# A change to a kernel

A Trainium2 kernel in raw Bass. Each change is traced through the code before it is run; then its result is given, and at the end why.

## The inputs

From the reference program:

~~~python
kernel_name = 'mk_decoder_postln_d2_seqx_r8_c4d401'
~~~

The reference program's inputs, by name, type and shape:

~~~text
x: float32 [16, 128, 128]
ctx_1024: float32 [16, 128, 128]
L0_attn_past_states: float32 [2, 1, 256, 128]
L0_attn_Wq: float32 [128, 128]
L0_attn_bq: float32 [128]
L0_attn_Wk: float32 [128, 128]
L0_attn_bk: float32 [128]
L0_attn_Wv: float32 [128, 128]
L0_attn_bv: float32 [128]
L0_attn_Wo: float32 [128, 128]
L0_attn_bo: float32 [128]
L0_attn_Wrq: float32 [128, 128]
L0_attn_brq: float32 [128]
L0_attn_Wrk: float32 [128, 128]
L0_attn_brk: float32 [128]
L0_attn_Wrv: float32 [128, 128]
L0_attn_brv: float32 [128]
L0_attn_Wg: float32 [256, 128]
L0_attn_bg: float32 [128]
L0_xattn_Wq: float32 [128, 128]
L0_xattn_bq: float32 [128]
L0_xattn_Wk: float32 [128, 128]
L0_xattn_bk: float32 [128]
L0_xattn_Wv: float32 [128, 128]
L0_xattn_bv: float32 [128]
L0_xattn_Wo: float32 [128, 128]
L0_xattn_bo: float32 [128]
L0_ffn_centroids: float32 [16, 128]
L0_ffn_expert_biases: float32 [16]
L0_ffn_Wr: float32 [16, 128, 128]
L0_ffn_br: float32 [16, 128]
L0_ffn_Ws: float32 [2, 128, 128]
L0_ffn_bs: float32 [2, 128]
L1_attn_g: float32 [1]
L1_attn_uv_w: float32 [640, 128]
L1_attn_gamma: float32 [2, 128]
L1_attn_beta: float32 [2, 128]
L1_attn_w_rel: float32 [255]
L1_attn_o_w: float32 [128, 256]
L1_attn_res_scale: float32 [128]
L1_xattn_Wq: float32 [128, 128]
L1_xattn_Wk: float32 [128, 128]
L1_xattn_Wv: float32 [128, 128]
L1_ffn_Wg: float32 [8, 128]
L1_ffn_ln_scale: float32 [8, 128]
L1_ffn_ln_bias: float32 [8, 128]
L1_ffn_W1: float32 [8, 128, 32]
L1_ffn_b1: float32 [8, 32]
L1_ffn_W2: float32 [8, 32, 128]
L1_ffn_b2: float32 [8, 128]
~~~

## The kernel

This version passes the check below. Parts that the changes do not touch are left out, as marked.

~~~python
from contextlib import ExitStack
import numpy as np
import concourse.bass as bass
from concourse import mybir
F32 = mybir.dt.float32
BF16 = mybir.dt.bfloat16
ALU = mybir.AluOpType
ACT = mybir.ActivationFunctionType
AX_X = mybir.AxisListType.X
P = 128
B = 16
NH, HD = 16, 8
# ... lines 13 to 19 left out
NE = 16
# ... lines 21 to 25 left out
def has(i, back):
    return not isinstance(i, int) or i >= back
def cap(v, most=B):
    return min(v, most) if isinstance(v, int) else v
def pipelined(eng, stages, count=B):
    deepest = max(lag for lag, _ in stages)
    peel = deepest + 2 + deepest % 2
    def step(n, parity):
        for lag, stage in stages:
            i = n - lag
            if not isinstance(i, int) or 0 <= i < count:
                stage(i, (parity - lag) % 2)
    for n in range(min(peel, count)):
        step(n, n)
    if peel < count:
        with eng.Fori(peel // 2, count // 2) as half:
            step(half * 2, 0)
            step(half * 2 + 1, 1)
    for n in range(count, count + deepest):
        step(n, n)
# ... lines 46 to 65 left out
    def after(self, name, count):
        return self[name], self.counted[name] + count
class Chip:
    pass
def declare(nc, ctx):
# ... lines 71 to 149 left out
    c.rest = sb("rest", [P, 2, 2 * P])
# ... lines 151 to 201 left out
    c.probs1_T = late([P, 2, P])
    c.small = late([P, 2, 4])
    c.choice = late([P, 3 * 8])
    c.mask = sb("mask", [P, 2, P], BF16)
    c.mask_T = late([P, 2, P], BF16)
    c.hid = late([P, 2, 2, P])
    c.masked = late([P, 2, 2, P])
    c.banks = ctx.enter_context(nc.psum_tensor("banks", [P, 8, 512], F32))
    c.misc = c.banks[:, 0, :]
    c.ctx_bank = c.banks[:, 1, :]
    c.max_banks = [c.banks[:, 2, :], c.banks[:, 3, :]]
    c.score_banks = [c.banks[:, 4, :], c.banks[:, 5, :]]
    c.score_pairs = [c.banks[:, 4:6, :].rearrange("p a b -> p (a b)"), c.banks[:, 6:8, :].rearrange("p a b -> p (a b)")]
    c.turn_bank = c.banks[:, 6, :]
    c.proj_bank = c.banks[:, 7, :]
    c.sem = s = Signals(lambda name: ctx.enter_context(nc.semaphore(name)))
    s.own("load_", "past self rest")
    s.own("set_", "memset bias")
    s.own("past_", "proj k v hi rest mid lo turned kt")
    s.own("self_", "x0 x1")
    s.own("cross_", "x0 x1")
    s.own("one_", "kv0 kv1")
    s.own("rq_", "hi rest mid lo turned qt")
    s.own("rec_", "maxprod max negmax max_turned max_rows score exp pv ctx o_turned recip norm ctx_sum "
                  "ctx_turned ctx_t out_pair gate_prod tanh gate diff mixed mix out_turned y stats")
    s.own("prep_", "a b c d")
    s.own("tables_", "gau")
    s.own("store_", "norm out")
    s.share([
        ("self_", "proj qk v hi rest mid lo q_turned k_turned qt kt maxprod*4 max*4 max_turned max_rows score*4 exp*4 "
                  "pv*4 ctx o_turned recip norm ctx_turned ctx_t out out_T keep rq_proj rq"),
        ("cross_", "proj qk v hi rest mid lo q_turned k_turned qt kt maxprod*4 max*4 max_turned max_rows score*4 "
                   "exp*4 pv*4 ctx o_turned recip norm ctx_turned ctx_t out out_T keep x_norm x_turned x_t stats"),
        ("moe_", "x_norm keep x_turned x_t logits_prod logits gate=%d shifted=1 exp=1 gates_turned=2 gates_t=2 "
                 "gate_rows*4 scaled*4 prod*4 out_t=4 out_turned=4 out=4 stats=4" % GATE_STEPS),
        ("gau_", "x_norm keep x_turned x_t proj base silu turn turn2 half rope qk biased kernel av h out_prod "
                 "out stats"),
        ("one_", "x_norm keep x_turned x_t proj qkv score max bias probs recip turned probs_t pv out stats"),
        ("top_", "x_norm keep x_turned x_t logits_prod logits choice*4 mask turned mask_t rows hidden gelu masked "
                 "out_prod out stats"),
    ])
    s.share([("ln%d_" % n, "var=7 std=1 rstd=1 scale2=1 aux=7 aux_std=1" if n == 3 else
              "var=7 std=1 rstd=1 scale2=1 aux=6 aux_std=1" if n == 5 else
              "var=7 std=1 rstd=1 scale2=0 aux=0 aux_std=0") for n in range(1, 7)])
    return c
Q_HI, Q_MID, Q_LO = slice(2, 5), slice(1, 6, 4), slice(0, 1)
K_HI, K_MID, K_LO = slice(0, 3), slice(3, 6, 2), slice(4, 5)
def slots(parts, which):
    return parts.rearrange("p j (s w) -> p j s w", s=SLOTS)[:, :, which, :]
def spread(x, n):
    return x.rearrange("p (j w) -> p j w", j=NJ).unsqueeze(2).broadcast_to([P, NJ, n, 2 * HD])
def pairs(x):
    return x.rearrange("p (j w) -> p j w", j=NJ)
def one_slot(parts, which):
    return parts.rearrange("p j (s w) -> p j s w", s=SLOTS)[:, :, which, :]
def lags(ph):
    return (1, 2, 3, 4) if ph == "cross_" else (0, 1, 2, 3)
def attention_pe(c, pe, ph):
    nc, s = c.nc, c.sem
    cross = ph == "cross_"
    A, Bs, C, D = lags(ph)
    misc_read = "out" if cross else "rq"
    def project(i, u):
        pe.wait_ge(*s.after(ph + "x%d" % u, (i - u) * 8 + 16))
        if cross:
            pe.wait_ge(*s.after(ph + "x_t", i + 1))
            nc.tensor.matmul(c.proj_bank[:, P:3 * P], c.kv_T[:, u, :], c.w_xkv[:, :], start=True, stop=True)
            nc.tensor.matmul(c.proj_bank[:, 0:P], c.x_T[:, u, :], c.w_xq[:, :],
                             start=True, stop=True).then_inc(s[ph + "proj"], 1)
            return
        if has(i, 1):
            pe.wait_ge(*s.after(ph + "v", i))
        nc.tensor.matmul(c.proj_bank[:, 0:3 * P], c.x_T[:, u, :], c.w_qkv[:, :],
                         start=True, stop=True).then_inc(s[ph + "proj"], 1)
    def turn_x(i, u):
        pe.wait_ge(*s.after(ph + "x_norm", i + 1))
        if has(i, 1):
            pe.wait_ge(*s.after(ph + "v", i))
        nc.tensor.transpose(c.proj_bank[:, 3 * P:4 * P], c.x_n[:, u, :], c.ident_f[:, :]).then_inc(s[ph + "x_turned"], 1)
    def turn_q(i, u):
# ... lines 282 to 289 stand in the diff
        last.then_inc(s[ph + "q_turned"], 1)
    def turn_k(i, u):
        pe.wait_ge(*s.after(ph + "qt", i + 1))
        for j in range(NJ):
            last = nc.tensor.transpose(c.turn_bank.bitcast(BF16)[0:ROWS, j * P:(j + 1) * P],
                                       c.parts[:, u, 1, j, :], c.ident_b[:, :])
        last.then_inc(s[ph + "k_turned"], 1)
    def max_scores(k):
        def stage(i, u):
            if k == 0:
                pe.wait_ge(*s.after(ph + "qt", i + 1))
                pe.wait_ge(*s.after(ph + "kt", i + 1))
            if k >= 2 or has(i, 1):
                pe.wait_ge(*s.after(ph + "max", i * 4 + (k - 1)))
            for j in (2 * k, 2 * k + 1):
                last = nc.tensor.matmul(c.max_banks[k % 2][:, (j % 2) * PAIR:(j % 2 + 1) * PAIR],
                                        c.QT[0:ROWS, u, j, :], c.KT[0:ROWS, u, 2 * j:2 * j + 2, :],
                                        start=True, stop=True)
            last.then_inc(s[ph + "maxprod"], 1)
        return stage
    def turn_max(i, u):
        pe.wait_ge(*s.after(ph + "max", i * 4 + 4))
        if has(i, 2):
            pe.wait_ge(*s.after(ph + misc_read, i - 1))
        nc.tensor.transpose(c.misc.bitcast(BF16)[ROWS:P, 0:P], c.negmax[:, u, :], c.ident_b[:, :])\
            .then_inc(s[ph + "max_turned"], 1)
    def scores(k):
        def stage(i, u):
            if k == 0:
                pe.wait_ge(*s.after(ph + "max_rows", i + 1))
            if k >= 2 or has(i, 1):
                pe.wait_ge(*s.after(ph + "exp", i * 4 + (k - 1)))
            for q in range(4):
                h = 4 * k + q
                last = nc.tensor.matmul(c.score_banks[k % 2][:, q * P:(q + 1) * P], c.KT[:, u, h, :],
                                        c.QT[:, u, h // 2, :], start=True, stop=True)
            last.then_inc(s[ph + "score"], 1)
        return stage
    def values(k):
        def stage(i, u):
            pe.wait_ge(*s.after(ph + "exp", i * 4 + k + 1))
            if k == 0 and has(i, 1):
                pe.wait_ge(*s.after(ph + "ctx", i))
            for q in range(4):
                last = nc.tensor.matmul(c.ctx_bank[HV * q:HV * (q + 1), k * P:(k + 1) * P],
                                        c.V[:, u, 4 * k + q, :], c.probs[:, k, q * P:(q + 1) * P],
                                        start=True, stop=True)
            last.then_inc(s[ph + "pv"], 1)
        return stage
    def turn_ctx(i, u):
        pe.wait_ge(*s.after(ph + "ctx", i + 1))
        pe.wait_ge(*s.after(ph + "max_rows", cap(i + 2)))
        if has(i, 1):
            pe.wait_ge(*s.after(ph + misc_read, i))
        for g in range(4):
            last = nc.tensor.transpose(c.misc[:, g * P:(g + 1) * P], c.o_T[:, u, g * P:(g + 1) * P],
                                       c.ident_f[:, :])
        last.then_inc(s[ph + "o_turned"], 1)
    def turn_norm(i, u):
        pe.wait_ge(*s.after(ph + "norm", i + 1))
        nc.tensor.transpose(c.misc[:, 0:P], c.ctx[:, u, :], c.ident_f[:, :]).then_inc(s[ph + "ctx_turned"], 1)
    def project_out(i, u):
        pe.wait_ge(*s.after(ph + "ctx_t", i + 1))
        if cross:
            nc.tensor.matmul(c.misc[:, 0:P], c.ctx_T[:, u, :], c.w_xo[:, :],
                             start=True, stop=True).then_inc(s[ph + "out_T"], 1)
            return
        nc.tensor.matmul(c.misc[:, 0:P], c.w_o[:, :], c.ctx_T[:, u, :],
                         start=True, stop=True).then_inc(s[ph + "out_T"], 1)
    def project_rq(i, u):
        pe.wait_ge(*s.after(ph + "out", i + 1))
        nc.tensor.matmul(c.misc[:, 0:P], c.out_Ts[:, u, :], c.w_rq[:, :],
# ... lines 362 to 376 stand in the diff
    A, Bs, C, D = lags(ph)
    def high(i, u):
        act.wait_ge(*s.after(ph + "qk", i + 1))
        if has(i, 2):
            act.wait_ge(*s.after(ph + "k_turned", i - 1))
        nc.scalar.copy(slots(c.parts[:, u, 0], Q_HI), spread(c.qk[:, u, 0:P], 3))
        nc.scalar.copy(slots(c.parts[:, u, 1], K_HI), spread(c.qk[:, u, P:2 * P], 3)).then_inc(s[ph + "hi"], 1)
    def middle(i, u):
        act.wait_ge(*s.after(ph + "rest", i + 1))
        nc.scalar.copy(slots(c.parts[:, u, 0], Q_MID), spread(c.rest[:, u, 0:P], 2))
        nc.scalar.copy(slots(c.parts[:, u, 1], K_MID), spread(c.rest[:, u, P:2 * P], 2)).then_inc(s[ph + "mid"], 1)
    def exp(k):
        def stage(i, u):
            act.wait_ge(*s.after(ph + "score", i * 4 + k + 1))
            if has(i, 1):
                act.wait_ge(*s.after(ph + "pv", i * 4 + (k - 3)))
            nc.scalar.activation(c.probs[:, k, 0:4 * P], c.score_banks[k % 2], ACT.Exp,
                                 scale=HEAD_SCALE).then_inc(s[ph + "exp"], 1)
        return stage
    def copy_q(i, u):
        act.wait_ge(*s.after(ph + "q_turned", i + 1))
        if has(i, 2):
            act.wait_ge(*s.after(ph + "score", i * 4 - 4))
        nc.scalar.copy(c.QT[0:ROWS, u], c.turn_bank.bitcast(BF16)[0:ROWS, :]
                       .rearrange("p (j t) -> p j t", j=NJ)).then_inc(s[ph + "qt"], 1)
    def copy_ctx(i, u):
        act.wait_ge(*s.after(ph + "pv", i * 4 + 4))
        if has(i, 2):
            act.wait_ge(*s.after(ph + "o_turned", i - 1))
        nc.scalar.copy(c.o_T[:, u, :], c.ctx_bank).then_inc(s[ph + "ctx"], 1)
    def copy_norm(i, u):
        act.wait_ge(*s.after(ph + "ctx_turned", i + 1))
        if has(i, 2):
            act.wait_ge(*s.after(ph + "out_T", i - 1))
        nc.scalar.copy(c.ctx_T[:, u, :], c.misc[:, 0:P]).then_inc(s[ph + "ctx_t"], 1)
    def copy_out(i, u):
        act.wait_ge(*s.after(ph + "out_T", i + 1))
        if has(i, 2):
            act.wait_ge(*s.after(ph + "rq_proj", i - 1))
            act.wait_ge(*s.after(ph + "keep", i - 1))
        nc.scalar.activation(c.out_Ts[:, u, :], c.misc[:, 0:P], ACT.Identity, bias=c.b_o[:, 0:1])\
            .then_inc(s[ph + "out"], 1)
    def copy_x(i, u):
        act.wait_ge(*s.after(ph + "x_turned", i + 1))
        if has(i, 2):
            act.wait_ge(*s.after(ph + "proj", i - 1))
        nc.scalar.copy(c.x_T[:, u, :], c.proj_bank[:, 3 * P:4 * P]).then_inc(s[ph + "x_t"], 1)
    def high_rq(i, u):
        act.wait_ge(*s.after("self_rq", i + 1))
        if has(i, 2):
            act.wait_ge(*s.after("rq_turned", i - 1))
        nc.scalar.copy(slots(c.rq_parts[:, u], Q_HI),
                       spread(c.rq[:, at(i), :].rearrange("p a d -> p (a d)"), 3)).then_inc(s["rq_hi"], 1)
    def middle_rq(i, u):
        act.wait_ge(*s.after("rq_rest", i + 1))
        nc.scalar.copy(slots(c.rq_parts[:, u], Q_MID), spread(c.rq_rest[:, u, :], 2)).then_inc(s["rq_mid"], 1)
    def copy_rq(i, u):
        act.wait_ge(*s.after("rq_turned", i + 1))
        nc.scalar.copy(c.rQT[0:ROWS, :, bass.ds(i * P, P)],
                       c.turn_bank.bitcast(BF16)[0:ROWS, :].rearrange("p (j t) -> p j t", j=NJ)).then_inc(s["rq_qt"], 1)
    if cross:
# ... lines 438 to 446 stand in the diff
    A, Bs, C, D = lags(ph)
    bias = c.b_xqkv if cross else c.b_qkv
    def add_bias(i, u):
        dve.wait_ge(*s.after(ph + "proj", i + 1))
        if has(i, 2):
            dve.wait_ge(*s.after(ph + "hi", i - 1))
        nc.vector.tensor_tensor(c.qk[:, u, :], c.proj_bank[:, 0:2 * P], bias[:, 0:2 * P], ALU.add)\
            .then_inc(s[ph + "qk"], 1)
    def add_v_bias(i, u):
        if has(i, 2):
            dve.wait_ge(*s.after(ph + "pv", i * 4 - 4))
        nc.vector.tensor_tensor(c.V[:, u, :, 0:HD], c.proj_bank[:, 2 * P:3 * P].rearrange("p (h d) -> p h d", h=NH),
                                bias[:, 2 * P:3 * P].rearrange("p (h d) -> p h d", h=NH), ALU.add)\
            .then_inc(s[ph + "v"], 1)
    def rest(i, u):
        dve.wait_ge(*s.after(ph + "hi", i + 1))
        if has(i, 2):
            dve.wait_ge(*s.after(ph + "mid", i - 1))
        both = c.parts[:, u].rearrange("p g j (s w) -> p (g j) s w", s=SLOTS)[:, :, 2, :]
        nc.vector.tensor_tensor(c.rest[:, u].rearrange("p (j w) -> p j w", w=2 * HD),
                                c.qk[:, u].rearrange("p (j w) -> p j w", w=2 * HD), both, ALU.subtract)\
            .then_inc(s[ph + "rest"], 1)
    def low(i, u):
        dve.wait_ge(*s.after(ph + "mid", i + 1))
        nc.vector.tensor_tensor(one_slot(c.parts[:, u, 0], 0), pairs(c.rest[:, u, 0:P]),
                                one_slot(c.parts[:, u, 0], 5), ALU.subtract)
        nc.vector.tensor_tensor(one_slot(c.parts[:, u, 1], 4), pairs(c.rest[:, u, P:2 * P]),
                                one_slot(c.parts[:, u, 1], 5), ALU.subtract).then_inc(s[ph + "lo"], 1)
    def copy_k(i, u):
        dve.wait_ge(*s.after(ph + "k_turned", i + 1))
        if has(i, 2):
            dve.wait_ge(*s.after(ph + "score", i * 4 - 4))
        src = c.turn_bank.bitcast(BF16)[0:ROWS, :].rearrange("p (j t) -> p j t", j=NJ)
        dst = c.KT[0:ROWS, u].rearrange("p (j two) t -> p two j t", two=2)
        nc.vector.tensor_scalar(dst[:, 0], src, c.head_mask[0:ROWS, 0:1], None, ALU.mult)
        nc.vector.tensor_scalar(dst[:, 1], src, c.head_mask[0:ROWS, 1:2], None, ALU.mult).then_inc(s[ph + "kt"], 1)
    def maximum(k):
        def stage(i, u):
            dve.wait_ge(*s.after(ph + "maxprod", i * 4 + k + 1))
            if k == 0 and has(i, 2):
                dve.wait_ge(*s.after(ph + "max_turned", i - 1))
            nc.vector.tensor_reduce(c.negmax[:, u, 4 * k:4 * k + 4],
                                    c.max_banks[k % 2].rearrange("p (h t) -> p h t", h=4), AX_X, ALU.max,
                                    negate=True).then_inc(s[ph + "max"], 1)
        return stage
    def max_rows(i, u):
        dve.wait_ge(*s.after(ph + "max_turned", i + 1))
        if has(i, 2):
            dve.wait_ge(*s.after(ph + "score", i * 4 - 4))
        nc.vector.tensor_copy(c.QT[ROWS:P, u], c.misc.bitcast(BF16)[ROWS:P, 0:P].unsqueeze(1)
                              .broadcast_to([P - ROWS, NJ, P])).then_inc(s[ph + "max_rows"], 1)
    def normalise(i, u):
        dve.wait_ge(*s.after(ph + "o_turned", i + 1))
        turned = c.misc.rearrange("p (h v) -> p h v", h=NH)
        nc.vector.reciprocal(c.recip[:, u, :], turned[:, :, HD]).then_inc(s[ph + "recip"], 1)
        dve.wait_ge(*s.after(ph + "recip", i + 1))
        if has(i, 2):
            dve.wait_ge(*s.after(ph + "ctx_turned", i - 1))
        nc.vector.scalar_tensor_tensor(c.ctx[:, u, :].rearrange("p (h d) -> p h d", h=NH), turned[:, :, 0:HD],
                                       2.0 if cross else 1.0,
                                       c.recip[:, u, :].unsqueeze(2).broadcast_to([P, NH, HD]), ALU.mult, ALU.mult)\
            .then_inc(s[ph + "norm"], 1)
    def add_rq_bias(i, u):
        dve.wait_ge(*s.after(ph + "rq_proj", i + 1))
        nc.vector.tensor_tensor(c.rq[:, at(i), :].rearrange("p a d -> p (a d)"), c.misc[:, 0:P], c.b_rq[:, :],
                                ALU.add).then_inc(s[ph + "rq"], 1)
    def norm_x(i, u):
        if has(i, 2):
            dve.wait_ge(*s.after(ph + "x_turned", i - 1))
            dve.wait_ge(*s.after(ph + "keep", i - 1))
        nc.vector.tensor_scalar(c.x_n[:, u, :], c.Y[:, at(i), :].rearrange("p a d -> p (a d)"),
                                c.mean[:, at(i)], c.rstd[:, at(i)], ALU.subtract, ALU.mult)\
            .then_inc(s[ph + "x_norm"], 1)
    def add_out(i, u):
        dve.wait_ge(*s.after(ph + "out_T", i + 1))
        dve.wait_ge(*s.after(ph + "keep", i + 1))
        y = c.Y[:, at(i), :].rearrange("p a d -> p (a d)")
        nc.vector.tensor_tensor(y, c.misc[:, 0:P], y, ALU.add).then_inc(s[ph + "out"], 1)
    def statistics(i, u):
        dve.wait_ge(*s.after(ph + "out", i + 1))
        nc.vector.bn_stats(c.ln_raw[:, at(i), :].rearrange("p a q -> p (a q)"),
                           c.Y[:, at(i), :].rearrange("p a d -> p (a d)")).then_inc(s[ph + "stats"], 1)
    def rest_rq(i, u):
        dve.wait_ge(*s.after("rq_hi", i + 1))
        if has(i, 2):
            dve.wait_ge(*s.after("rq_mid", i - 1))
        nc.vector.tensor_tensor(pairs(c.rq_rest[:, u, :]), c.rq[:, at(i), :].rearrange("p a (j w) -> p (a j) w", j=NJ),
                                one_slot(c.rq_parts[:, u], 2), ALU.subtract).then_inc(s["rq_rest"], 1)
    def low_rq(i, u):
        dve.wait_ge(*s.after("rq_mid", i + 1))
        nc.vector.tensor_tensor(one_slot(c.rq_parts[:, u], 0), pairs(c.rq_rest[:, u, :]),
                                one_slot(c.rq_parts[:, u], 5), ALU.subtract).then_inc(s["rq_lo"], 1)
    if cross:
        dve.wait_ge(*s.after("ln1_rstd", 1))
        pipelined(dve, [(C, max_rows), (A, add_bias), (Bs, copy_k), (D, normalise),
# ... lines 542 to 550 stand in the diff
        pool.wait_ge(*s.after(ph + "x_norm", i + 1))
        pool.tensor_tensor(c.Y[:, at(i), :].rearrange("p a d -> p (a d)"), c.x_n[:, u, :], c.b_xo[:, :], ALU.add)\
            .then_inc(s[ph + "keep"], 1)
    def keep(i, u):
        pool.wait_ge(*s.after(ph + "out", i + 1))
        pool.tensor_copy(c.out_T[:, bass.ds(i * P, P)], c.out_Ts[:, u, :]).then_inc(s[ph + "keep"], 1)
    pipelined(pool, [(0, residual) if ph == "cross_" else (3, keep)])
def attention_sp(c, sp, ph, x_T, dst, others=None):
    s = c.sem
    def load(i, u):
        if has(i, 2):
            sp.wait_ge(*s.after(ph + "proj", i - 1))
        sp.dma_start(dst[:, u, :], x_T[at(i)].rearrange("a p t -> p (a t)")).then_inc(s[ph + src + "%d" % u], 16)
        if others and isinstance(i, int) and i == 1:
            others()
    src = "kv" if ph == "one_" else "x"
    pipelined(sp, [(0, load)])
N_PAST = NP_PAST * S_PAST // P
def past_keys_pe(c, pe):
    nc, s = c.nc, c.sem
    def project(t, u):
        if t:
            pe.wait_ge(*s.after("past_v", t))
        nc.tensor.matmul(c.proj_bank[:, 0:2 * P], c.past_T[:, t * P:(t + 1) * P], c.w_rkv[:, :],
                         start=True, stop=True).then_inc(s["past_proj"], 1)
    def turn(t, u):
        pe.wait_ge(*s.after("past_lo", t + 1))
        if t:
            pe.wait_ge(*s.after("past_kt", t))
        for j in range(NJ):
            last = nc.tensor.transpose(c.turn_bank.bitcast(BF16)[0:ROWS, j * P:(j + 1) * P],
                                       c.parts[:, u, 1, j, :], c.ident_b[:, :])
        last.then_inc(s["past_turned"], 1)
    pe.wait_ge(*s.after("load_past", c.n_load_past * 16))
    pipelined(pe, [(0, project), (1, turn)], N_PAST)
def past_keys_act(c, act):
    nc, s = c.nc, c.sem
    def high(t, u):
        act.wait_ge(*s.after("past_k", t + 1))
        if t >= 2:
            act.wait_ge(*s.after("past_turned", t - 1))
        nc.scalar.copy(slots(c.parts[:, u, 1], K_HI), spread(c.qk[:, u, P:2 * P], 3)).then_inc(s["past_hi"], 1)
    def middle(t, u):
        act.wait_ge(*s.after("past_rest", t + 1))
        nc.scalar.copy(slots(c.parts[:, u, 1], K_MID), spread(c.rest[:, u, P:2 * P], 2)).then_inc(s["past_mid"], 1)
    pipelined(act, [(0, high), (0, middle)], N_PAST)
def past_keys_dve(c, dve):
    nc, s = c.nc, c.sem
    def add_bias(t, u):
        dve.wait_ge(*s.after("past_proj", t + 1))
        nc.vector.tensor_tensor(c.qk[:, u, P:2 * P], c.proj_bank[:, 0:P], c.b_rkv[:, 0:P], ALU.add)\
            .then_inc(s["past_k"], 1)
        nc.vector.scalar_tensor_tensor(c.rV[:, t, :, 0:HD], c.proj_bank[:, P:2 * P].rearrange("p (h d) -> p h d", h=NH),
                                       0.5, c.b_rv_half[:, :].rearrange("p (h d) -> p h d", h=NH),
                                       ALU.mult, ALU.add).then_inc(s["past_v"], 1)
    def rest(t, u):
        dve.wait_ge(*s.after("past_hi", t + 1))
        if t >= 2:
            dve.wait_ge(*s.after("past_mid", t - 1))
        nc.vector.tensor_tensor(pairs(c.rest[:, u, P:2 * P]), pairs(c.qk[:, u, P:2 * P]),
                                one_slot(c.parts[:, u, 1], 2), ALU.subtract).then_inc(s["past_rest"], 1)
    def low(t, u):
        dve.wait_ge(*s.after("past_mid", t + 1))
        nc.vector.tensor_tensor(one_slot(c.parts[:, u, 1], 4), pairs(c.rest[:, u, P:2 * P]),
                                one_slot(c.parts[:, u, 1], 5), ALU.subtract).then_inc(s["past_lo"], 1)
    def copy(t, u):
        dve.wait_ge(*s.after("past_turned", t + 1))
        src = c.turn_bank.bitcast(BF16)[0:ROWS, :].rearrange("p (j t) -> p j t", j=NJ)
        dst = c.rKT[0:ROWS, :, t * P:(t + 1) * P].rearrange("p (j two) t -> p two j t", two=2)
        nc.vector.tensor_scalar(dst[:, 0], src, c.head_mask[0:ROWS, 0:1], None, ALU.mult)
        nc.vector.tensor_scalar(dst[:, 1], src, c.head_mask[0:ROWS, 1:2], None, ALU.mult).then_inc(s["past_kt"], 1)
    dve.wait_ge(*s.after("load_past", c.n_load_past * 16))
    nc.vector.tensor_scalar(c.b_rv_half[:, :], c.b_rkv[:, P:2 * P], 0.5, None, ALU.mult)
    nc.vector.tensor_scalar(c.b_g_half[:, :], c.b_g[:, :], 0.5, None, ALU.mult).then_inc(s["set_bias"], 1)
    dve.wait_ge(*s.after("set_bias", 1))
    dve.wait_ge(*s.after("set_memset", 7))
    pipelined(dve, [(0, add_bias), (0, rest), (1, copy), (0, low)], N_PAST)
LEAD = 4
def over_pairs(eng, body):
    body(0)
# ... lines 631 to 638 left out
def past_attention_pe(c, pe):
    nc, s = c.nc, c.sem
    def max_scores(m, h):
        for v in range(2):
            if has_pair(m, -1) or h > 0:
                pe.wait_ge(*s.after("rec_max", m * 32 + (2 * h - 1 + v)))
            nc.tensor.matmul(c.max_banks[v], c.rQT[0:ROWS, h // 2, bass.ds(m * PAIR + v * P, P)],
                             c.rKT[0:ROWS, h, :], start=True, stop=True).then_inc(s["rec_maxprod"], 1)
# ... lines 647 to 652 left out
    def scores(n, k):
        g, t = k // 4, k % 4
        if k == 0:
            pe.wait_ge(*s.after("rec_max_rows", n + 1))
        if k >= 2 or has_pair(n, -1):
            pe.wait_ge(*s.after("rec_exp", n * 16 + (k - 1)))
        for q in range(4):
            h = 4 * g + q
            last = nc.tensor.matmul(c.score_pairs[k % 2][:, q * PAIR:(q + 1) * PAIR],
                                    c.rKT[:, h, t * P:(t + 1) * P], c.rQT[:, h // 2, bass.ds(n * PAIR, PAIR)],
                                    start=True, stop=True)
        last.then_inc(s["rec_score"], 1)
    def values(n, k):
        g, t = k // 4, k % 4
        past, half = t // 2, t % 2
        pe.wait_ge(*s.after("rec_exp", n * 16 + (k + 1)))
        if t == 0 and (g > 0 or has_pair(n, -1)):
            pe.wait_ge(*s.after("rec_ctx", n * 4 + g))
        for q in range(4):
            last = nc.tensor.matmul(c.ctx_bank[HV * q:HV * (q + 1), past * PAIR:(past + 1) * PAIR],
                                    c.rV[:, t, 4 * g + q, :], c.probs[:, k % 4, q * PAIR:(q + 1) * PAIR],
                                    start=(half == 0), stop=(half == 1))
        last.then_inc(s["rec_pv"], 1)
# ... lines 676 to 699 left out
    def body(n):
        for k in range(16):
            scores(n, k)
            if k > 0:
                values(n, k - 1)
            elif has_pair(n, -1):
                values(n - 1, 15)
            h, ahead = max_step(k)
            if has_pair(n, ahead):
                max_scores(n + ahead, h)
# ... lines 710 to 743 left out
    pe.wait_ge(*s.after("rq_qt", B))
    pe.wait_ge(*s.after("past_kt", N_PAST))
    for h in range(NH):
        max_scores(0, h)
    for h in range(LEAD):
        max_scores(1, h)
# ... lines 750 to 752 left out
    values(n, 15)
# ... lines 754 to 759 left out
def past_attention_act(c, act):
    nc, s = c.nc, c.sem
    def exp(n, k):
        act.wait_ge(*s.after("rec_score", n * 16 + (k + 1)))
        if k >= 4 or has_pair(n, -1):
            act.wait_ge(*s.after("rec_pv", n * 16 + (k - 3)))
        nc.scalar.activation(c.probs[:, k % 4, :], c.score_pairs[k % 2], ACT.Exp, scale=HEAD_SCALE)\
            .then_inc(s["rec_exp"], 1)
    def copy_ctx(n, g):
# ... lines 769 to 772 left out
    def max_rows(m):
# ... lines 774 to 792 left out
    def body(n):
        for k in range(16):
            exp(n, k)
            if k == 0 and has_pair(n, -1):
                copy_ctx(n - 1, 3)
            if k in (4, 8, 12):
                copy_ctx(n, k // 4 - 1)
# ... lines 800 to 803 left out
            if k == 13 and has_pair(n, 1):
                max_rows(n + 1)
    max_rows(0)
    over_pairs(act, body)
    n = NPAIR - 1
    copy_ctx(n, 3)
    copy_sum(n)
    tanh(n)
def past_attention_dve(c, dve):
    nc, s = c.nc, c.sem
    def maximum(m, h):
        if h == 0 and has_pair(m, -1):
            dve.wait_ge(*s.after("rec_negmax", m))
        for v in range(2):
            dve.wait_ge(*s.after("rec_maxprod", m * 32 + (2 * h + v + 1)))
            out = c.negmax[:, v, h:h + NH + 1:NH]
            nc.vector.tensor_reduce(out, c.max_banks[v].rearrange("p (a t) -> p a t", a=NP_PAST), AX_X, ALU.max,
                                    negate=True).then_inc(s["rec_max"], 1)
# ... lines 822 to 826 left out
    def normalise(n, g):
# ... lines 828 to 847 left out
    def body(n):
        for k in range(16):
            h, ahead = max_step(k)
            if has_pair(n, ahead):
                if h == 0:
                    hand_over(n + ahead - 1)
                maximum(n + ahead, h)
# ... lines 855 to 857 left out
            if k == 2 and before:
                normalise(n - 1, 3)
            if k in (6, 10, 14):
                normalise(n, k // 4 - 1)
# ... lines 862 to 865 left out
    for h in range(NH):
        maximum(0, h)
    hand_over(0)
    for h in range(LEAD):
        maximum(1, h)
    over_pairs(dve, body)
    n = NPAIR - 1
    normalise(n, 3)
# ... lines 874 to 956 left out
def route_pe(c, pe):
# ... lines 958 to 964 left out
    pipelined(pe, [(0, front_pe(c, pe, "moe_", False)), (1, logits)])
# ... lines 966 to 971 left out
def route_act(c, act):
# ... lines 973 to 976 left out
    pipelined(act, [(0, keep_x), (0, front_act(c, act, "moe_", "logits_prod"))])
    act.wait_ge(*s.after("moe_shifted", 1))
    nc.scalar.activation(c.route[:, 1], c.route[:, 0], ACT.Exp).then_inc(s["moe_exp"], 1)
def route_dve(c, dve):
    nc, s = c.nc, c.sem
    def add_bias(i, u):
# ... lines 983 to 986 left out
    pipelined(dve, [(0, front_dve(c, dve, "moe_", False)), (1, add_bias)])
# ... lines 988 to 1016 left out
    high, middle, low = (c.gate_parts[:, :, n * NE:(n + 1) * NE] for n in range(3))
    step(nc.vector.tensor_copy(high, c.route[:, 4]))
    step(nc.vector.tensor_tensor(c.route[:, 5], c.route[:, 4], high, ALU.subtract))
    step(nc.vector.tensor_copy(middle, c.route[:, 5]))
    step(nc.vector.tensor_tensor(low, c.route[:, 5], middle, ALU.subtract))
# ... lines 1022 to 1026 left out
def route_pool(c, pool):
# ... lines 1028 to 1032 left out
    pipelined(pool, [(0, keep)])
# ... lines 1034 to 1099 left out
def gau_pe(c, pe):
# ... lines 1101 to 1133 left out
    pipelined(pe, [(3, average), (4, output), (2, product), (1, project), (0, front_pe(c, pe, "gau_", True))])
def gau_act(c, act):
# ... lines 1136 to 1147 left out
    pipelined(act, [(1, silu), (0, front_act(c, act, "gau_", "proj"))])
def gau_dve(c, dve):
# ... lines 1150 to 1190 left out
    pipelined(dve, [(0, front_dve(c, dve, "gau_", True)), (3, gate), (4, add_out), (2, kernel_matrix),
                    (4, statistics_stage(c, dve, "gau_")), (1, turn)])
def gau_pool(c, pool):
# ... lines 1194 to 1204 left out
    pipelined(pool, [(1, turn2), (0, keep)])
# ... lines 1206 to 1225 left out
def one_head_pe(c, pe):
# ... lines 1227 to 1236 left out
    def scores(i, u):
        pe.wait_ge(*s.after("one_qkv", i + 1))
        if has(i, 1):
            pe.wait_ge(*s.after("one_probs", i))
        nc.tensor.matmul(c.banks[:, 5, 0:P], c.qkv1[:, u, 0:P], c.qkv1[:, u, P:2 * P], start=True, stop=True)\
            .then_inc(s["one_score"], 1)
# ... lines 1243 to 1247 left out
    def values(i, u):
        pe.wait_ge(*s.after("one_probs_t", i + 1))
        if has(i, 1):
            pe.wait_ge(*s.after("one_out", i))
        nc.tensor.matmul(c.banks[:, 3, 0:P], c.probs1_T[:, u, :], c.qkv1[:, u, 2 * P:3 * P], start=True, stop=True)\
            .then_inc(s["one_pv"], 1)
    pipelined(pe, [(3, turn_probs), (2, scores), (1, project), (3, values), (0, front_pe(c, pe, "one_", False))])
def one_head_act(c, act):
# ... lines 1256 to 1261 left out
    def exp(i, u):
        act.wait_ge(*s.after("one_bias", i + 1))
        if has(i, 2):
            act.wait_ge(*s.after("one_turned", i - 1))
            act.wait_ge(*s.after("one_recip", i - 1))
        nc.scalar.activation(c.probs1[:, u, :], c.banks[:, 5, 0:P], ACT.Exp, bias=c.small[:, u, 1:2], scale=ONE_SCALE,
                             accum_out=c.small[:, u, 2:3]).then_inc(s["one_probs"], 1)
    pipelined(act, [(2, exp), (1, copy_qkv), (0, front_act(c, act, "one_", "proj"))])
def one_head_dve(c, dve):
    nc, s = c.nc, c.sem
    def maximum(i, u):
        dve.wait_ge(*s.after("one_score", i + 1))
        if has(i, 2):
            dve.wait_ge(*s.after("one_bias", i - 1))
        nc.vector.tensor_reduce(c.small[:, u, 0:1], c.banks[:, 5, 0:P], AX_X, ALU.max, negate=True)\
            .then_inc(s["one_max"], 1)
        dve.wait_ge(*s.after("one_max", i + 1))
        if has(i, 2):
            dve.wait_ge(*s.after("one_probs", i - 1))
        nc.vector.tensor_scalar(c.small[:, u, 1:2], c.small[:, u, 0:1], ONE_SCALE, None, ALU.mult)\
            .then_inc(s["one_bias"], 1)
# ... lines 1283 to 1298 left out
    pipelined(dve, [(0, front_dve(c, dve, "one_", False)), (3, copy_probs), (2, maximum), (3, add_out),
                    (3, statistics_stage(c, dve, "one_"))])
def keep_pool(c, pool, ph):
# ... lines 1302 to 1305 left out
    pipelined(pool, [(0, keep)])
NX, HX = 8, 32
def top1_pe(c, pe):
# ... lines 1309 to 1344 left out
    pipelined(pe, [(2, turn_mask), (1, hidden), (3, output), (2, mask_rows), (0, front_pe(c, pe, "top_", True))])
def top1_act(c, act):
# ... lines 1347 to 1355 left out
    pipelined(act, [(1, gelu), (0, front_act(c, act, "top_", "hidden"))])
def top1_dve(c, dve):
# ... lines 1358 to 1398 left out
    pipelined(dve, [(0, front_dve(c, dve, "top_", True)), (2, copy_mask), (1, choose), (2, mask_hidden),
# ... lines 1400 to 1492 left out
def program(nc, a, out):
    with ExitStack() as ctx:
# ... lines 1495 to 1511 left out
        def _(sp):
# ... lines 1513 to 1515 left out
            def rest():
# ... lines 1517 to 1519 left out
            attention_sp(c, sp, "self_", a["x_T"], c.x_T, rest)
# ... lines 1521 to 1703 left out
~~~

## The check

Each version is built for the chip and then run in the instruction-level simulator with its race detector on. The run must end, and the outputs must be finite and agree with the reference within bounds. A version can fail by a data race, a semaphore race, a deadlock, NaN or inf, wrong values, a read of memory that it has not written, or a refusal by the build. The simulator fills memory that was never written with NaN and refuses most reads of bytes that still belong to an earlier tile.

## Change 1, to the kernel above

~~~diff
--- before.py
+++ after.py
@@ -282,8 +282,8 @@
         pe.wait_ge(*s.after(ph + "lo", i + 1))
         if has(i, 1):
             pe.wait_ge(*s.after(ph + "kt", i))
-        if not cross and has(i, 4):
-            pe.wait_ge(*s.after("rq_qt", i - 3))
+        if not cross and has(i, 5):
+            pe.wait_ge(*s.after("rq_qt", i - 4))
         for j in range(NJ):
             last = nc.tensor.transpose(c.turn_bank.bitcast(BF16)[0:ROWS, j * P:(j + 1) * P],
                                        c.parts[:, u, 0, j, :], c.ident_b[:, :])
@@ -362,15 +362,16 @@
                          start=True, stop=True).then_inc(s[ph + "rq_proj"], 1)
     def turn_rq(i, u):
         pe.wait_ge(*s.after("rq_lo", i + 1))
-        pe.wait_ge(*s.after("self_kt", cap(i + 4)))
+        pe.wait_ge(*s.after("self_kt", cap(i + 5)))
         for j in range(NJ):
             last = nc.tensor.transpose(c.turn_bank.bitcast(BF16)[0:ROWS, j * P:(j + 1) * P],
                                        c.rq_parts[:, u, j, :], c.ident_b[:, :])
         last.then_inc(s["rq_turned"], 1)
     pipelined(pe, [(Bs, turn_q), (C, turn_max)] + ([(A, turn_x)] if cross else []) + [(A, project), (Bs, turn_k), (D, turn_ctx), (C, scores(0)), (C, scores(1)),
-               (D, turn_norm), (Bs, max_scores(0)), (Bs, max_scores(1)), (C, values(0)), (C, scores(2)),
+               (D, turn_norm), (Bs, max_scores(0)), (Bs, max_scores(1))] + ([] if cross else [(D + 2, turn_rq)]) +
+              [(C, values(0)), (C, scores(2)),
                (D, project_out), (C, values(1)), (C, scores(3)), (Bs, max_scores(2)), (C, values(2)),
-               (Bs, max_scores(3))] + ([] if cross else [(D, project_rq), (D + 1, turn_rq)]) + [(C, values(3))])
+               (Bs, max_scores(3))] + ([] if cross else [(D, project_rq)]) + [(C, values(3))])
 def attention_act(c, act, ph):
     nc, s = c.nc, c.sem
     cross = ph == "cross_"
@@ -438,9 +439,9 @@
         pipelined(act, [(A, copy_x), (Bs, copy_q), (A, high), (C, exp(0)), (C, exp(1)), (D, copy_norm), (A, middle),
                         (C, exp(2)), (C, exp(3)), (C, copy_ctx)])
         return
-    pipelined(act, [(D + 1, high_rq), (Bs, copy_q), (A, high), (D + 1, middle_rq), (C, exp(0)), (C, exp(1)),
-                    (D, copy_norm), (A, middle), (C, exp(2)), (D, copy_out), (C, exp(3)), (C, copy_ctx),
-                    (D + 1, copy_rq)])
+    pipelined(act, [(D + 1, high_rq), (Bs, copy_q), (A, high), (C, exp(0)), (C, exp(1)),
+                    (D, copy_norm), (A, middle), (C, exp(2)), (D, copy_out), (D + 1, middle_rq), (C, exp(3)),
+                    (D + 2, copy_rq), (C, copy_ctx)])
 def attention_dve(c, dve, ph):
     nc, s = c.nc, c.sem
     cross = ph == "cross_"
@@ -542,9 +543,9 @@
                         (A, rest), (Bs, maximum(0)), (Bs, maximum(1)), (A, low), (D, add_out),
                         (Bs, maximum(2)), (0, norm_x), (Bs, maximum(3)), (A, add_v_bias), (D, statistics)])
         return
-    pipelined(dve, [(C, max_rows), (D + 1, rest_rq), (A, add_bias), (Bs, copy_k), (D, normalise),
-                    (A, rest), (Bs, maximum(0)), (D + 1, low_rq), (Bs, maximum(1)), (A, low), (Bs, maximum(2)), (Bs, maximum(3)),
-                    (D, add_rq_bias), (A, add_v_bias)])
+    pipelined(dve, [(C, max_rows), (A, add_bias), (D + 1, rest_rq), (Bs, copy_k), (D, normalise),
+                    (A, rest), (Bs, maximum(0)), (Bs, maximum(1)), (A, low), (Bs, maximum(2)),
+                    (Bs, maximum(3)), (D, add_rq_bias), (A, add_v_bias), (D + 1, low_rq)])
 def attention_pool(c, pool, ph):
     s = c.sem
     def residual(i, u):
~~~

### Trace

1. The diff, hunk by hunk.
- `turn_q`: the guard moves from `has(i, 4)`/`rq_qt >= i - 3` to `has(i, 5)`/`rq_qt >= i - 4`. It touches `turn_bank` (bank 6).
- `turn_rq`: the `self_kt` wait moves from `cap(i + 4)` to `cap(i + 5)`. It also writes bank 6 and reads `rq_parts`.
- PE list: `turn_rq` goes from lag D+1 to D+2, ahead of `values(0)`. `project_rq` keeps its place relative to the `misc` users.
- ACT list: `middle_rq` (lag D+1) goes after `copy_out`. `copy_rq` goes to lag D+2, between `exp(3)` and `copy_ctx`.
- DVE list: `rest_rq` goes after `add_bias`, and `low_rq` goes to the end of the step. Both stay at lag D+1.

2. Lags and loop shape. `lags("self_")` gives A=0, Bs=1, C=2, D=3, so D+1=4 and D+2=5. On PE and ACT, deepest is 5 and `peel = 5 + 2 + 1 = 8`. Steps 0 to 7 are peeled, the `Fori(4, 8)` covers steps 8 to 15, and the drain covers 16 to 20. DVE has deepest 4, peel 6, a loop over 6 to 15 and a drain over 16 to 19. In the PE loop `turn_rq` has i = 3..10, so its uncapped `i + 5` is 8..15. In the drain i = 11..15 and the cap holds it at 16. In the loop `turn_q` has i >= 7, so an always-true `has(i, 5)` is right. The counts are legal.

3. Can `turn_q(i)` overwrite a turned rq that has not been copied? `turn_q(i)` runs at PE step i+1, and the last earlier `turn_rq` is at step i, with index i-5. The wait `rq_qt >= i - 4` means `copy_rq(i-5)` has finished. For i=5 it waits for 1, after `turn_rq(0)` at step 5. That line closes it.

4. Can `turn_rq(i)` overwrite keys that `copy_k` still reads? At step n=i+5 the preceding `turn_k` is n-1=i+4, whose copy makes `self_kt` equal i+5. The wait `cap(i + 5)` is exact through step 16, where `turn_rq(11)` waits for 16.

5. Can the steady state deadlock? Take step 10.
- PE `turn_rq(5)` waits `rq_lo >= 6`, from `low_rq(5)` at the end of DVE step 9.
- That needs `rq_mid >= 6`, from `middle_rq(5)` in ACT step 9 after `copy_out(6)`.
- `copy_out(6)` needs `project_out(6)` in PE step 9.
- At DVE step 9, `add_rq_bias(6)` needs `project_rq(6)` from PE step 9.
- `rest_rq(5)` in DVE step 9 needs `rq_hi >= 6`, from the first ACT stage of step 9. That stage needs `self_rq >= 6`, from `add_rq_bias(5)` at DVE step 8.
- ACT `copy_rq(5)` in step 10 waits for PE `turn_rq(5)`, which stands before `values(0)`.

Every edge points to an earlier place, so there is no cycle.

6. Are the small buffers safe? `high_rq(i)` overwrites `rq_parts[u]` after `rq_turned >= i - 1`, so `turn_rq(i-2)` has read it. `rest_rq(i)` overwrites `rq_rest[u]` after `rq_mid >= i - 1`. The other reader, `low_rq(i-2)`, precedes it on DVE by a whole step, and `rq_lo` for it is what releases `turn_rq(i-2)`, which `high_rq(i)` waited on. These close.

7. The drain: from step 17 no `turn_q` or `turn_k` runs, because `turn_q(16)` is out of range. Bank 6 is then written by `turn_rq(12)`, `(13)`, `(14)`, `(15)` in turn. Each must follow the `copy_rq` of its predecessor. `turn_rq` itself waits only for `rq_lo >= i + 1` and for `self_kt` at 16, which is already met. It has no `rq_qt` wait, so does another chain carry the order?

8. Before the change, `copy_rq(i-1)` stood at ACT step i+3 and `middle_rq(i)` at ACT step i+4. `rq_mid` therefore implied the earlier copy, through in-order ACT, which the Trainium skill's ScalarE and PSUM pages call strict FIFO. After the change `copy_rq(i-1)` is at ACT step i+4, the same step as `middle_rq(i)` and later in the list. So `rq_mid` for i no longer implies `copy_rq(i-1)`, and neither does `rq_lo`.

9. Step 17: is `turn_rq(12)` ordered after `copy_rq(11)`? `copy_rq(11)` is in ACT step 16, followed there by `copy_ctx(14)`. On PE step 17, `turn_ctx(14)` precedes `turn_rq(12)` and waits `pe.wait_ge(*s.after(ph + "ctx", i + 1))`, which is 15. That completion follows `copy_rq(11)` in ACT order. Closed.

10. Step 18: `turn_rq(13)` against `copy_rq(12)`. `copy_ctx(15)` follows `copy_rq(12)` in ACT step 17, and `turn_ctx(15)` on PE step 18 waits for `self_ctx` 16. Closed the same way.

11. Step 19: `turn_rq(14)` against `copy_rq(13)`. `turn_ctx` would have i=16 and is skipped, so step 19 of PE contains only `turn_rq(14)`. ACT step 18 holds, in order, `high_rq(14)`, `copy_norm(15)`, `copy_out(15)`, `middle_rq(14)`, `copy_rq(13)`.
- `turn_rq(14)` waits `rq_lo >= 15`.
- `low_rq(14)` waits `rq_mid >= 15`, given by `middle_rq(14)`, which is before `copy_rq(13)`.
- DVE step 18 also has `rest_rq(14)`, needing `rq_hi` 15, and `add_rq_bias(15)`, needing `project_rq(15)`. That needs `self_out` 16 from `copy_out(15)`, again before `copy_rq(13)`.

PE's own step 18 waits are `norm`, `ctx_t` and `out`, all released by work ahead of `copy_rq(13)`. Nothing makes `turn_rq(14)` wait for `rq_qt` 14.

12. How near are the accesses in time? `copy_rq(13)` starts right after `middle_rq(14)` if `rq_turned` is 14, and `turn_rq(13)` precedes `project_out(15)` on PE, so it is. `low_rq(14)` runs beside that copy on DVE, then `turn_rq(14)` writes the same `turn_bank` rows that the copy reads. The PSUM page also makes a TensorE write beside a ScalarE read in one bank and quadrant a collision.

13. Step 20 repeats it. `middle_rq(15)` precedes `copy_rq(14)` in ACT step 19, and `turn_rq(15)` waits only for `rq_lo` 16 and `self_kt` 16.

14. Other places: after the phase, `past_attention_pe` waits `rq_qt` for B before it uses the pair banks, which covers the final copy. `low_rq` after `add_v_bias` delays no stage of its own step. No operand shape or engine changes.

15. Weighing: the loops, semaphore counts and steady state hold, and steps 17 and 18 are saved by `self_ctx`. Steps 19 and 20 leave a write of bank 6 unordered with a read of the same bytes. This holds on every schedule and is the only fault found. The forecast is a data race on `turn_bank` between `turn_rq(14)` and `copy_rq(13)`.

Verdict before the run: it fails with a data race (chance of passing: 4 in 100).

### Result

The version failed with a data race.

~~~text
PsumBankConflict: PSUM bank conflict (core 0): PE WRITE(banks) and the earlier Activation READ(banks) both use PSUM bank 6, partitions 0-31, and nothing orders them: the earlier instruction is Activation instruction #244 and engine PE is only synchronized with Activation instructions through #243.
Prior Instruction I-4895 : ACT TensorCopy wait:S[rq_turned]>=14 out=[dt.bfloat16@shared_set+1664:[[24576, 96], [2048, 8], [1, 128]]] in=[dt.bfloat16@banks_set+6144:[[8192, 96], [1, 1024]]]  update:S[rq_qt]++1
Current Instruction I-1320 :  PE Matmult wait:S[self_kt]>=16 out=[dt.bfloat16@banks_set+6144:[[8192, 96], [1, 128]]] in=[dt.bfloat16@ident_b_set:[[128, 128], [1, 128]], dt.bfloat16@rq_parts_set:[[1536, 128], [1, 96]]] start_tensor_calc=True stop_tensor_calc=True is_transpose=True tile_size=(128, 128) tile_position=(0, 0) 
~~~

## Trying a fix

Step 11 found this: the Activation read of bank 6 with `wait:S[rq_turned]>=14` is `copy_rq(13)`, and the PE write with `S[self_kt]>=16` is `turn_rq(14)`. A repair must make each `turn_rq(i)` wait for `rq_qt` at `i`, which also covers step 13's pair.

~~~diff
--- before.py
+++ after.py
@@ -363,4 +363,6 @@
     def turn_rq(i, u):
         pe.wait_ge(*s.after("rq_lo", i + 1))
+        if has(i, 1):
+            pe.wait_ge(*s.after("rq_qt", i))
         pe.wait_ge(*s.after("self_kt", cap(i + 5)))
         for j in range(NJ):
~~~

`turn_rq(i)` now follows `copy_rq(i - 1)`, so steps 19 and 20 are ordered. While `turn_q(i + 4)` still runs, it waits for the same `rq_qt` count earlier in the PE step, so the loop gains no new dependency. In the drain, `copy_rq(i - 1)` needs only `turn_rq(i - 1)` and earlier work, so no cycle arises. The remaining risk is a second fault that the first hid, perhaps in left-out lines; it weighs little. Chance of passing: 93 in 100.

The patched version passed the check.

The run confirms that the order is complete and nothing deadlocks in the simulator; the patched version was not run on a chip. The patch cures the fault. The cause's "must make each `turn_rq(i)` wait" is too strong: only `turn_rq(14)` and `turn_rq(15)` lacked the order, and elsewhere `turn_q` or `turn_ctx` already carried it. The later lags and the moved stages of the change all stay.

## Why change 1 failed

The rule is the message's: a PE write and an Activation read of one PSUM bank and partitions need an order between them. The Trainium skill's PSUM page agrees. Before the change, `copy_rq(i-1)` stood last in the ACT step before that of `middle_rq(i)`. On a chip (not run), overlap in one bank and quadrant gives `PSUM_COLLISION` and wrong data, and the transpose also overwrites bytes still being read, so harm is possible.

The trace in hindsight. The forecast of the change was right, by the right cause. Step 11 decided it, with step 8 explaining the lost order.

Step 11's "PE's own step 18 waits are `norm`, `ctx_t` and `out`" is false as a list. That step also waits for `self_ctx` 16, `max_rows` 16 and `self_rq` 15 in `turn_ctx(15)`, and for `rq_lo` 14 and `self_kt` 16 in `turn_rq(13)`. All are released ahead of `copy_rq(13)`, so its conclusion stands. Step 8's citation is off in part: the strict FIFO order comes from the PSUM and TensorE pages, so the order that step 8 rests on holds.

The failing run supports steps 9 and 10 in part: the first conflict reported is after them. Step 13 named the same gap for `turn_rq(15)`; the patched version closes it with `rq_qt` 15.

To carry over. When a software-pipelined stage that frees a shared PSUM bank moves to a later lag, recheck the drain trips, where the stages whose waits ordered the next write may no longer run.
